# Rework of the last half-round: low-rank product accumulated chunk by chunk in PSUM, with scoring and transpose on 64 partitions

A Trainium2 kernel in raw Bass, reviewed for correctness before it was run.

## The reference

~~~python
import numpy as np
import jax
import jax.numpy as jnp
def _softmax(x, axis=-1):
    return jax.nn.softmax(x, axis=axis)
def _gelu(x):
    return jax.nn.gelu(x, approximate=True)
def _silu(x):
    return jax.nn.silu(x)
def _sigmoid(x):
    return jax.nn.sigmoid(x)
def _layernorm(x, axis=-1, eps=1e-05):
    m = jnp.mean(x, axis=axis, keepdims=True)
    v = jnp.var(x, axis=axis, keepdims=True)
    return (x - m) / jnp.sqrt(v + eps)
def _scatter_add(tgt, idx, src, axis=0):
    return tgt.at[idx].add(src)
def _segment_sum(src, seg, n):
    return jax.ops.segment_sum(src, seg, n)
kernel_name = 'mk_adaln_ffn_d2_seqx_r4_24f8ba'
def setup_inputs(seed: int=0):
    np.random.seed(seed)
    _w = jnp.asarray
    def _rec_inputs():
        import jax
        import jax.numpy as jnp
        _rk = jax.random.key(seed)
        x = -7.109e-05 + 0.9999 * jax.random.normal(jax.random.fold_in(_rk, 1), (64, 64, 1024), jnp.float32)
        _lenS = 64 - jax.random.randint(jax.random.fold_in(_rk, 7), (64,), 0, max(1, 64 // 4) + 1, jnp.int32)
        _lenS2 = 64 - jax.random.randint(jax.random.fold_in(_rk, 8), (64,), 0, max(1, 64 // 4) + 1, jnp.int32)
        itok_B_0_15 = jax.random.randint(jax.random.fold_in(_rk, 11), (64,), 0, 16, jnp.int32)
        itok_B_3_7 = jax.random.randint(jax.random.fold_in(_rk, 12), (64,), 3, 8, jnp.int32)
        return (x, itok_B_0_15, itok_B_3_7)
    x, itok_B_0_15, itok_B_3_7 = _rec_inputs()
    def _L0_cond_setup():
        import jax, jax.numpy as jnp
        import numpy as np
        NUM_CONDITIONS = 16
        IN_CH = 64
        OUT_CH = 64
        B = 64
        T = 1024
        key = jax.random.key(seed)
        k_x, k_w, k_c = jax.random.split(key, 3)
        x = jax.random.normal(k_x, (B, IN_CH, T), dtype=jnp.float32)
        bound = float(np.sqrt(6.0 / IN_CH))
        weights = jax.random.uniform(k_w, (NUM_CONDITIONS, IN_CH, OUT_CH), dtype=jnp.float32, minval=-bound, maxval=bound)
        condition = jax.random.randint(k_c, (B,), 0, NUM_CONDITIONS, dtype=jnp.int64)
        return {'x': x, 'weights': weights, 'condition': condition}
    _L0_cond_all = _L0_cond_setup()
    _L0_cond_in = {k: v for k, v in _L0_cond_all.items() if k in ('weights',)}
    del _L0_cond_all
    def _L0_ffn_setup():
        import jax, jax.numpy as jnp
        import numpy as np
        BATCH, TOK, DIM, OUT = (4, 512, 1024, 1024)
        E, R, TOP_K = (8, 16, 2)
        SCALING = 16.0 / R
        key = jax.random.key(seed)
        ks = jax.random.split(key, 6)
        return {'x': jax.random.normal(ks[0], (BATCH, TOK, DIM), dtype=jnp.float32), 'W_base': jax.random.normal(ks[1], (OUT, DIM), dtype=jnp.float32) / np.sqrt(DIM), 'b_base': jax.random.normal(ks[2], (OUT,), dtype=jnp.float32) * 0.01, 'W_gate': jax.random.normal(ks[3], (E, DIM), dtype=jnp.float32) * 0.01, 'A': jax.random.normal(ks[4], (E, R, DIM), dtype=jnp.float32) / np.sqrt(DIM), 'B': jax.random.normal(ks[5], (OUT, OUT // OUT * R * 0 + R), dtype=jnp.float32)[None].repeat(E, 0) * 0.0 + jax.random.normal(ks[5], (E, OUT, R), dtype=jnp.float32) * 0.02}
    _L0_ffn_all = _L0_ffn_setup()
    _L0_ffn_in = {k: v for k, v in _L0_ffn_all.items() if k in ('W_base', 'b_base', 'W_gate', 'A', 'B')}
    del _L0_ffn_all
    def _L1_cond_setup():
        import jax, jax.numpy as jnp
        import numpy as np
        MAX_LORAS, OUT, IN = (8, 1024, 1024)
        B, S = (4, 512)
        key = jax.random.key(seed)
        k1, k2, k3 = jax.random.split(key, 3)
        x = jax.random.normal(k1, (B, S, IN), dtype=jnp.float32)
        weight = jax.random.normal(k2, (MAX_LORAS, OUT, IN), dtype=jnp.float32) * 0.02
        adapter_ids = jax.random.randint(k3, (B,), 0, MAX_LORAS, dtype=jnp.int32)
        return {'x': x, 'weight': weight, 'adapter_ids': adapter_ids}
    _L1_cond_all = _L1_cond_setup()
    _L1_cond_in = {k: v for k, v in _L1_cond_all.items() if k in ('weight',)}
    del _L1_cond_all
    def _L1_ffn_setup():
        import jax, jax.numpy as jnp
        import numpy as np
        ALPHA = 32
        R = 16
        SCALING = ALPHA / R
        key = jax.random.key(seed)
        k1, k2, k3, k4 = jax.random.split(key, 4)
        B_, S, D = (4, 512, 1024)
        H, r, O = (8, R, 1024)
        x = jax.random.normal(k1, (B_, S, D), dtype=jnp.float32)
        A = jax.random.normal(k2, (H, r, D), dtype=jnp.float32) * 0.02
        Bm = jax.random.normal(k3, (H, O, r), dtype=jnp.float32) * 0.02
        Wr = jax.random.normal(k4, (H, D), dtype=jnp.float32) * 0.02
        br = jnp.zeros((H,), dtype=jnp.float32)
        return {'x': x, 'A': A, 'B': Bm, 'Wr': Wr, 'br': br}
    _L1_ffn_all = _L1_ffn_setup()
    _L1_ffn_in = {k: v for k, v in _L1_ffn_all.items() if k in ('A', 'B', 'Wr', 'br')}
    del _L1_ffn_all
    return {'x': x, 'itok_B_0_15': itok_B_0_15, 'itok_B_3_7': itok_B_3_7, 'L0_cond_weights': _L0_cond_in['weights'], 'L0_ffn_W_base': _L0_ffn_in['W_base'], 'L0_ffn_b_base': _L0_ffn_in['b_base'], 'L0_ffn_W_gate': _L0_ffn_in['W_gate'], 'L0_ffn_A': _L0_ffn_in['A'], 'L0_ffn_B': _L0_ffn_in['B'], 'L1_cond_weight': _L1_cond_in['weight'], 'L1_ffn_A': _L1_ffn_in['A'], 'L1_ffn_B': _L1_ffn_in['B'], 'L1_ffn_Wr': _L1_ffn_in['Wr'], 'L1_ffn_br': _L1_ffn_in['br']}
def reference(x, itok_B_0_15, itok_B_3_7, L0_cond_weights, L0_ffn_W_base, L0_ffn_b_base, L0_ffn_W_gate, L0_ffn_A, L0_ffn_B, L1_cond_weight, L1_ffn_A, L1_ffn_B, L1_ffn_Wr, L1_ffn_br):
    import jax
    import jax.numpy as jnp
    def _L0_cond_ref(x, weights, condition):
        import jax, jax.numpy as jnp
        import numpy as np
        NUM_CONDITIONS = 16
        IN_CH = 64
        OUT_CH = 64
        B = 64
        T = 1024
        W = weights[condition]
        return jnp.einsum('bct,bcd->bdt', x, W)
    def _L0_ffn_ref(x, W_base, b_base, W_gate, A, B):
        import jax, jax.numpy as jnp
        import numpy as np
        BATCH, TOK, DIM, OUT = (4, 512, 1024, 1024)
        E, R, TOP_K = (8, 16, 2)
        SCALING = 16.0 / R
        result = jnp.einsum('bnd,od->bno', x, W_base) + b_base
        logits = jnp.einsum('bnd,ed->bne', x, W_gate)
        probs = jax.nn.softmax(logits.astype(jnp.float32), axis=-1)
        top_p, top_i = jax.lax.top_k(probs, TOP_K)
        top_p = top_p / jnp.sum(top_p, axis=-1, keepdims=True)
        top_p = top_p.astype(x.dtype)
        route_w = jnp.sum(jax.nn.one_hot(top_i, E, dtype=x.dtype) * top_p[..., None], axis=-2)
        h = jnp.einsum('bnd,erd->bner', x, A)
        hw = h * route_w[..., None]
        delta = jnp.einsum('bner,eor->bno', hw, B)
        return result + delta * SCALING
    def _L1_cond_ref(x, weight, adapter_ids):
        import jax, jax.numpy as jnp
        import numpy as np
        MAX_LORAS, OUT, IN = (8, 1024, 1024)
        B, S = (4, 512)
        w = weight[adapter_ids]
        return jnp.einsum('bsi,boi->bso', x, w)
    def _L1_ffn_ref(x, A, B, Wr, br):
        import jax, jax.numpy as jnp
        import numpy as np
        ALPHA = 32
        R = 16
        SCALING = ALPHA / R
        H = A.shape[0]
        router_logits = jnp.einsum('bsd,hd->bsh', x, Wr) + br
        scores = H * jax.nn.softmax(router_logits, axis=-1)
        low = jnp.einsum('bsd,hrd->bshr', x, A)
        out = jnp.einsum('bshr,hor,bsh->bso', low, B, scores)
        return SCALING * out
    x = x + _L0_ffn_ref(_L0_cond_ref(x, L0_cond_weights, itok_B_0_15), L0_ffn_W_base, L0_ffn_b_base, L0_ffn_W_gate, L0_ffn_A, L0_ffn_B)
    x = x + _L1_ffn_ref(_L1_cond_ref(x, L1_cond_weight, itok_B_3_7), L1_ffn_A, L1_ffn_B, L1_ffn_Wr, L1_ffn_br)
    return x
_drawn_inputs = setup_inputs
def setup_inputs(seed=0):
    import zlib
    import numpy as np
    out = dict(_drawn_inputs(seed))
    spreads = {'L1_ffn_br': (0.0, 0.542)}
    factors = {'L0_ffn_b_base': 8.0}
    for name, (base, spread) in spreads.items():
        noise = np.random.default_rng([zlib.crc32(name.encode()), seed]).standard_normal(out[name].shape)
        drawn = base * np.exp(spread * noise) if base else spread * noise
        out[name] = jnp.asarray(drawn.astype(out[name].dtype))
    for name, factor in factors.items():
        out[name] = (out[name] * factor).astype(out[name].dtype)
    return out
~~~

## The kernel before

This version passed the check below.

Parts that the change does not touch are left out, as marked.

~~~python
from contextlib import ExitStack
import concourse.bass as bass
from concourse import mybir
F32 = mybir.dt.float32
F32R = mybir.dt.float32r
I32 = mybir.dt.int32
U32 = mybir.dt.uint32
ALU = mybir.AluOpType
ACT = mybir.ActivationFunctionType
AX = mybir.AxisListType
P = 128
SAMPLES = 64
CH = 64
D = 1024
KC = D // P
TOKENS = SAMPLES * CH
T = 512
ROUNDS = TOKENS // T
TILES = T // P
PER = T // CH
CONDS = 16
EXPERTS = 8
RANK = 16
HR = EXPERTS * RANK
HG = HR + EXPERTS
L1_SCALE = 16.0
UNITS = EXPERTS * KC
STAGE = KC
BANKS = 4
SLOTS = 3
HALF = KC // 2
WARM = 24
A, B = slice(0, T // 2), slice(T // 2, T)
ALL = slice(0, T)
def build(nc, x, x_turned, cond_ids, adapter_ids, w_cond, w0, g0, bias, b0, w1, ag1, b1, br, folded, out):
    with ExitStack() as ctx:
        def sb(name, shape, dt):
            return ctx.enter_context(nc.sbuf_tensor(name, shape, dt))
        def ps(name):
            return ctx.enter_context(nc.psum_tensor(name, [P, T], F32))
        def sem(name):
            return ctx.enter_context(nc.semaphore(name))
        w_hi = sb("w_hi", [P, KC, D], F32R)
        with nc.sbuf_tensor("w_raw", [P, KC, D], F32) as w_raw:
            pass
        w_lo = sb("w_lo", [P, KC, D], F32R)
        with nc.sbuf_tensor("g_raw", [P, KC, 2, HG], F32) as g_raw:
            pass
        g_hl = sb("g_hl", [P, KC, 2, HG], F32R)
        b0_hi = sb("b0_hi", [P, D], F32R)
        with nc.sbuf_tensor("b0_raw", [P, D], F32) as b0_raw:
            pass
        b0_lo = sb("b0_lo", [P, D], F32R)
        b1_hi = sb("b1_hi", [P, D], F32R)
        with nc.sbuf_tensor("b1_raw", [P, D], F32) as b1_raw:
            pass
        b1_lo = sb("b1_lo", [P, D], F32R)
        yT = sb("yT", [P, 2, KC, T], F32R)
        x_rows = sb("x_rows", [P, TILES, D], F32)
        with nc.sbuf_tensor("stage", [P, STAGE, D], F32) as stage:
            pass
        xT = sb("xT", [P, 4, HALF, T], F32)
        with nc.sbuf_tensor("ag1_raw", [P, KC, HG], F32) as ag1_raw:
            pass
        x1T = sb("x1T", [P, 2, KC, 2, CH], F32R)
        adapter = sb("adapter", [P, SLOTS, KC, 2, HG], F32R)
        hwT = sb("hwT", [P, 2, T], F32R)
        lwT = sb("lwT", [P, 2, T], F32R)
        wc = sb("wc", [P, TILES, P], F32)
        identity = sb("identity", [P, P], F32)
        hg = sb("hg", [P, TILES, HG], F32)
        lg = sb("lg", [P, TILES, HG], F32)
        rows = sb("rows", [P, TILES, HR], F32)
        low_hi = sb("low_hi", [P, HG], F32)
        low_lo = sb("low_lo", [P, HG], F32)
        bias_cols = sb("bias_cols", [P, KC], F32)
        br_rows = sb("br_rows", [P, EXPERTS], F32)
# ... lines 78 to 96 left out
        below1 = sb("below1", [P, TILES, EXPERTS], F32)
        exp1 = sb("exp1", [P, TILES, EXPERTS], F32)
        sum1 = sb("sum1", [P, TILES], F32)
        inv1 = sb("inv1", [P, TILES], F32)
        inv16 = sb("inv16", [P, TILES], F32)
        score = sb("score", [P, TILES, EXPERTS], F32)
        scratch = x_rows[0:1, 0, :]
        EE = EXPERTS * EXPERTS
        asks = scratch[:, 0:EXPERTS * SAMPLES].rearrange("p (e s) -> p e s", e=EXPERTS)
        lower = scratch[:, 512:512 + EE].rearrange("p (e j) -> p e j", e=EXPERTS)
        pairs = scratch[:, 576:576 + EE].rearrange("p (j e) -> p j e", j=EXPERTS)
        ids_f = scratch[:, 640:640 + SAMPLES]
        used = scratch[:, 704:712]
        used_before = scratch[:, 712:720]
        used_no = scratch[:, 720:728]
        plan_f = scratch[:, 728:737]
        not_first = scratch[:, 744:752]
        base_ps = [ps(f"base_ps{n}") for n in range(4)]
        mix_ps = [ps(f"mix_ps{n}") for n in range(2)]
        low_ps = ps("low_ps")
        out_ps = ps("out_ps")
        hg_banks = [mix_ps[0], mix_ps[1], low_ps, out_ps]
        low_banks = [low_ps, out_ps]
        ids_landed = sem("ids_landed")
        small_landed = sem("small_landed")
        ag1_landed = sem("ag1_landed")
        unit_landed = [sem(f"unit_landed{s}") for s in range(STAGE)]
        unit_done = sem("unit_done")
        unit_copied = sem("unit_copied")
        folded_lo = sem("folded_lo")
        folded_stored = [sem(f"folded_stored{p}") for p in range(2)]
# ... lines 128 to 152 left out
        main_done = sem("main_done")
        x1_done = sem("x1_done")
        x1T_hi_done = sem("x1T_hi_done")
        x1T_lo_done = sem("x1T_lo_done")
        low_done = sem("low_done")
        halves_summed = sem("halves_summed")
        lg_done = sem("lg_done")
        score_step = sem("score_step")
        exp1_done = sem("exp1_done")
        lwT_done = sem("lwT_done")
        lwT_hi_done = sem("lwT_hi_done")
        lwT_lo_done = sem("lwT_lo_done")
        out_done = sem("out_done")
        final_done = sem("final_done")
        PLAN_STEPS = 14
        ROUTE_STEPS = 20
        SCORE_STEPS = 8
        SIDES = KC + 1 + 4 + 1
        HALF0 = KC
        B0_SPLIT = HALF0 + 1
        HALF1 = B0_SPLIT
        def at(q, r, per, n=0):
            return 2 * per * q + (per * r + n)
        def every_other(q, r, per):
            return per * q + (per * (r // 2) + per)
        def adapters_in_use(eng):
            eng.wait_ge(plan_step, PLAN_STEPS)
            return eng.value_load(plan[0:1, EXPERTS:EXPERTS + 1], min_val=2, max_val=EXPERTS)
        def adapter_at(eng, n):
            return eng.value_load(plan[0:1, bass.ds(n, 1)], min_val=0, max_val=EXPERTS - 1)
        def first_adapter(eng):
            eng.wait_ge(ids_landed, 16)
            return eng.value_load(ids[0:1, SAMPLES:SAMPLES + 1], min_val=0, max_val=EXPERTS - 1)
        def chunk(r, n):
            return xT[:, (2 * r + n // HALF) % 4, n % HALF, :]
        def half_of(r, p):
            return (2 * r + p) % 4
        block = ctx.enter_context(nc.Block())
        @block.sync
        def _(sp):
            def load_unit(e, c):
                sp.dma_start(stage[:, c, :], w1[bass.ds(KC * e + c, 1), :, :].rearrange("a p n -> (a p) n")
                             ).then_inc(unit_landed[c], 16)
            def load_x(q, r):
                for t in range(TILES):
                    sp.dma_start(x_rows[:, t, :], x[bass.ds(at(q, r, TILES, t), 1), :, :].rearrange("a p n -> (a p) n")
                                 ).then_inc(x_landed, 16)
            def load_wc(q, r):
                for i in range(PER):
                    no = sp.value_load(ids[0:1, bass.ds(at(q, r, PER, i), 1)], min_val=0, max_val=CONDS - 1)
                    half = slice((i % 2) * CH, (i % 2 + 1) * CH)
                    sp.dma_start(wc[half, i // 2, half], w_cond[bass.ds(no, 1), :, :].rearrange("a p n -> (a p) n")
                                 ).then_inc(wc_landed, 16)
            def load_w(k, half, many=1):
                cols = slice(half * T, (half + 1) * T)
                sp.dma_start(w_raw[:, k:k + many, cols], w0[:, k:k + many, cols]
                             ).then_inc(w_landed[k if half == 0 else KC + k // 2], 16)
            def load_xT(q, r, p):
                h = half_of(r, p)
# ... lines 212 to 214 left out
            def store_out(q, r, pair, toks=ALL):
# ... lines 216 to 218 left out
                sp.dma_start(out[bass.ds(at(q, r, 4, pair), 1), :, :, toks].rearrange("a p k n -> (a p) k n"),
                             xT[:, h, two, toks]).then_inc(stored[h], 16)
            def iteration(q, r, l0=True, l1=True, ahead=True):
                if ahead:
                    sp.wait_ge(yT_done, at(q, r + 1, KC))
                    load_x(q, r + 1)
                    load_wc(q, r + 1)
# ... lines 226 to 228 left out
                if l1:
                    for pair in range(4):
                        store_out(q, r - 1, pair)
            sp.dma_start(ids[:, SAMPLES:], adapter_ids).then_inc(ids_landed, 16)
            sp.dma_start(ag1_raw[:, :, :].rearrange("p k n -> p (k n)"), ag1).then_inc(ag1_landed, 16)
            e = first_adapter(sp)
# ... lines 235 to 263 left out
            for h in range(4):
                sp.wait_ge(stored[h], 32 * ROUNDS // 2 + 32 + (32 if h >= 2 else 0))
        @block.tensor
        def _(pe):
# ... lines 268 to 271 left out
            def fold(n):
                for c in range(KC):
                    pe.wait_ge(unit_landed[c], 16 * n + 16)
                    pe.wait_ge(unit_copied, KC * n + c + 1)
                    for oc in range(KC):
                        mm = pe.matmul(base_ps[c % BANKS][:, 0:HG], stage[:, c, oc * P:(oc + 1) * P],
                                       ag1_raw[:, oc, :], start=(oc == 0), stop=(oc == KC - 1))
                    mm.then_inc(unit_done, 1)
            def mix(q, r, k):
                if k == 0:
                    pe.wait_ge(x_landed, at(q, r, 16 * TILES, 16 * TILES))
                    pe.wait_ge(wc_landed, at(q, r, 16 * PER, 16 * PER))
                if k >= 2:
                    pe.wait_ge(yT_lo_done, at(q, r, KC, k - 1))
                for t in range(TILES):
                    mm = pe.matmul(mix_ps[k % 2][:, t * P:(t + 1) * P], x_rows[:, t, k * P:(k + 1) * P], wc[:, t, :],
                                   start=True, stop=True, skip_group_check=True)
                mm.then_inc(yT_done, 1)
            def gates(q, r):
                for t in range(TILES):
# ... lines 292 to 294 left out
                    for k in range(KC):
                        if t == 0 and k in (0, KC - 1):
                            pe.wait_ge(yT_lo_done, at(q, r, KC, KC - 1 if k == 0 else KC))
                        pe.matmul(hg_banks[t][:, 0:2 * HG], yT[:, 0, k, tile], g_hl[:, k, :, :].rearrange("p h n -> p (h n)"),
                                  start=(k == 0), stop=False, skip_group_check=True)
                        mm = pe.matmul(hg_banks[t][:, 0:HG], yT[:, 1, k, tile], g_hl[:, k, 0, :],
                                       start=False, stop=(k == KC - 1), skip_group_check=True)
                    mm.then_inc(hg_done, 1)
            def base(q, r, half, k, toks=ALL):
                bank = ALL if toks == ALL else A
                for n in range(4):
                    if k == 0:
                        if half == 1:
                            pe.wait_ge(x1_done, at(q, r + (toks == B), KC, n + 1))
                        elif toks == B:
                            pe.wait_ge(x1_done, at(q, r, KC, HALF + n + 1))
                        elif half == 0 and (r >= 1 or not isinstance(q, int)):
                            pe.wait_ge(x1_done, at(q, r - 1, KC, HALF + n + 1))
                    cols = slice((HALF * half + n) * P, (HALF * half + n + 1) * P)
                    product(base_ps[n][:, bank], w_hi[:, k, cols], w_lo[:, k, cols], yT[:, 0, k, toks],
                            yT[:, 1, k, toks], k == 0, False)
            def delta(half, toks=ALL):
                bank = ALL if toks == ALL else A
                for n in range(4):
                    cols = slice((HALF * half + n) * P, (HALF * half + n + 1) * P)
                    product(base_ps[n][:, bank], b0_hi[:, cols], b0_lo[:, cols], hwT[:, 0, toks], hwT[:, 1, toks],
                            False, True).then_inc(main_done, 1)
            def make_low(q, r, i, banks):
                pe.wait_ge(adapter_landed[i % SLOTS], 16 * at(q, r, (3, 3, 2)[i % SLOTS], i // SLOTS + 1))
                pe.wait_ge(x1T_lo_done, at(q, r, 2 * PER, 2 * i + 2))
                if i >= 2:
                    pe.wait_ge(lg_done, at(q, r, PER, i - 1))
                bank = banks[i % 2]
                for k in range(KC):
                    mm = pe.matmul(bank[:, 0:2 * HG], x1T[:, i % 2, k, :, :].rearrange("p h n -> p (h n)"),
                                   adapter[:, i % SLOTS, k, :, :].rearrange("p h n -> p (h n)"),
                                   start=(k == 0), stop=(k == KC - 1))
                mm.then_inc(low_done, 1)
            def turn_hw(q, r):
                pe.wait_ge(route_step, at(q, r, ROUTE_STEPS, ROUTE_STEPS))
                for t in range(TILES):
                    mm = pe.transpose(mix_ps[0][:, t * P:(t + 1) * P], rows[:, t, :], identity[:, :])
                mm.then_inc(hwT_done, 1)
            def turn_lw(q, r, tiles=range(TILES)):
                pe.wait_ge(score_step, at(q, r, SCORE_STEPS, SCORE_STEPS))
                for t in tiles:
                    mm = pe.transpose(low_ps[:, t * P:(t + 1) * P], rows[:, t, :], identity[:, :])
                mm.then_inc(lwT_done, 1)
            def make_out(q, r, n, bank, free, toks=ALL):
                if n == 0:
                    pe.wait_ge(lwT_lo_done, at(q, r, 1, 1))
                if free:
                    pe.wait_ge(final_done, at(q, r, KC, KC + free))
                cols = slice(n * P, (n + 1) * P)
                product(bank, b1_hi[:, cols], b1_lo[:, cols], lwT[:, 0, toks], lwT[:, 1, toks], True, True
                        ).then_inc(out_done, 1)
            def iteration(q, r, l1=True, ahead=True, toks=ALL):
                first = isinstance(q, int) and r == 0
                if first:
# ... lines 354 to 397 left out
            with pe.Fori(0, (ROUNDS - 2) // 2) as q:
                for r in (1, 2):
                    iteration(q, r)
            last = ROUNDS - 1
            iteration(0, last, ahead=False, toks=A)
            for k in range(KC):
                base(0, last, 0, k, B)
                if 2 <= k < 2 + HALF:
                    if k < 4:
                        pe.wait_ge(final_done, KC * ROUNDS - 1 + k - 2)
                    make_low(0, last, k - 2, low_banks)
            delta(0, B)
            for k in range(KC):
                base(0, last, 1, k, B)
                if k == 1:
                    turn_lw(0, last, range(TILES // 2))
                for n in ((), (), (0,), (1, 2), (3, 4), (5, 6), (7,), ())[k]:
                    make_out(0, last, n, (out_ps, low_ps)[n % 2][:, A], max(n - 1, 0), A)
            delta(1, B)
            for i in range(HALF, PER):
                make_low(0, last, i, mix_ps)
            turn_lw(0, ROUNDS, range(TILES // 2, TILES))
            for n in range(KC):
                make_out(0, ROUNDS, n, base_ps[n % 4][:, A], max(n - 3, 0), B)
        @block.scalar
        def _(act):
            act.dma_start(ids[:, 0:SAMPLES], cond_ids).then_inc(small_landed, 16)
            act.dma_start(br_rows[:, :], br.partition_broadcast(P)).then_inc(small_landed, 16)
            act.dma_start(bias_cols[:, :], bias).then_inc(small_landed, 16)
            act.wait_ge(const_set, 5)
            act.activation(one_col[:, :], identity[:, 0:1], ACT.Exp)
            def take_unit(n, c, again):
                act.wait_ge(unit_done, KC * n + c + 1 + STAGE)
                if again:
                    act.wait_ge(folded_stored[c // HALF], 16 * n)
                if again or c >= 4:
                    act.wait_ge(folded_lo, KC * n + c - 3)
                act.copy(adapter[:, 0, c, 0, :], base_ps[c % BANKS][:, 0:HG])
                act.copy(hg[:, c % 4, :], base_ps[c % BANKS][:, 0:HG]).then_inc(unit_copied, 1)
            def take_adapter(n, e, again):
                for p in range(2):
                    half = slice(p * HALF, (p + 1) * HALF)
                    for c in range(p * HALF, (p + 1) * HALF):
                        take_unit(n, c, again)
                    act.wait_ge(folded_lo, KC * n + (p + 1) * HALF)
                    act.dma_start(folded[bass.ds(e, 1), :, half, :, :].rearrange("a p k h n -> (a p) k h n").bitcast(F32),
                                  adapter[:, 0, half, :, :].bitcast(F32)).then_inc(folded_stored[p], 16)
            def yT_high(q, r, k):
                act.wait_ge(yT_done, at(q, r, KC, k + 1))
                act.copy(yT[:, 0, k, :], mix_ps[k % 2][:, :]).then_inc(yT_hi_done, 1)
            def x1T_high(q, r, i):
                last = isinstance(q, int) and r == ROUNDS - 1
                if i == 0 or i == HALF and last:
                    act.wait_ge(x1_done, at(q, r + (i == HALF), KC, KC))
                act.wait_ge(low_done, at(q, r, PER, PER + i - 1))
                for p in range(2):
                    act.copy(x1T[:, i % 2, p * HALF:(p + 1) * HALF, 0, :], xT[:, half_of(r, p), :, i * CH:(i + 1) * CH]
                             ).then_inc(x1T_hi_done, 1)
            def score_exp(q, r, tiles=slice(0, TILES)):
                act.wait_ge(score_step, at(q, r, SCORE_STEPS, 3))
                act.activation(exp1[:, tiles, :], below1[:, tiles, :], ACT.Exp).then_inc(exp1_done, 1)
            def lwT_high(q, r, toks=ALL):
                act.wait_ge(lwT_done, at(q, r, 1, 1))
                act.copy(lwT[:, 0, toks], low_ps[:, toks]).then_inc(lwT_hi_done, 1)
            def iteration(q, r, l1=True, ahead=True):
                if l1:
                    x1T_high(q, r - 1, 0)
                    x1T_high(q, r - 1, 1)
                act.wait_ge(route_step, at(q, r, ROUTE_STEPS, 6))
                act.activation(top_exp[:, :, :], top_d[:, :, :], ACT.Exp).then_inc(top_exp_done, 1)
                if l1:
                    for i in range(2, PER):
                        x1T_high(q, r - 1, i)
                act.wait_ge(hwT_done, at(q, r, 1, 1))
                act.copy(hwT[:, 0, :], mix_ps[0][:, :]).then_inc(hwT_hi_done, 1)
                if l1:
                    score_exp(q, r - 1)
# ... lines 475 to 477 left out
                if l1:
                    lwT_high(q, r - 1)
                if ahead:
                    for k in range(2, KC):
                        yT_high(q, r + 1, k)
            e = first_adapter(act)
            take_adapter(0, e, False)
            total = adapters_in_use(act)
            with act.Fori(1, total) as n:
                e = adapter_at(act, n)
                take_adapter(n, e, True)
            for k in range(KC):
                yT_high(0, 0, k)
            iteration(0, 0, l1=False)
            with act.Fori(0, (ROUNDS - 2) // 2) as q:
                for r in (1, 2):
                    iteration(q, r)
            iteration(0, ROUNDS - 1, ahead=False)
            for p in range(2):
                for i in range(p * HALF, (p + 1) * HALF):
                    x1T_high(0, ROUNDS - 1, i)
                score_exp(0, ROUNDS - 1 + p, slice(2 * p, 2 * p + 2))
                lwT_high(0, ROUNDS - 1 + p, (A, B)[p])
        @block.vector
        def _(dve):
            for e in range(EXPERTS):
                last = dve.memset(expert_no[:, e:e + 1], float(e))
            last.then_inc(expert_no_set, 1)
            dve.memset(max1[:, :], 0.0).then_inc(low_done, PER)
            dve.memset(inv16[:, :], 0.0).then_inc(final_done, KC)
            dve.memset(top_inv[:, :], 0.0).then_inc(unit_done, STAGE)
            dve.memset(inv1[:, :], 0.0).then_inc(unit_copied, BANKS)
            for h in range(4):
                dve.memset(sum1[:, h:h + 1], 0.0).then_inc(stored[h], 32)
            def plan_after(instruction, step):
                instruction.then_inc(plan_step, 1)
                dve.wait_ge(plan_step, step)
            over_e = [1, EXPERTS, EXPERTS]
            e_rows = expert_no[0:1, :].unsqueeze(2).to_broadcast(over_e)
            e_cols = expert_no[0:1, :].unsqueeze(1).to_broadcast(over_e)
            dve.wait_ge(expert_no_set, 1)
# ... lines 519 to 540 left out
            def split(hi, lo, raw, landed, n):
                dve.wait_ge(landed, 16)
                dve.tensor_copy(hi, raw).then_inc(side_hi, 1)
                dve.wait_ge(side_hi, n + 1)
                dve.tensor_tensor(lo, raw, hi, ALU.subtract).then_inc(side_lo, 1)
            def yT_low(q, r, k):
                dve.wait_ge(yT_hi_done, at(q, r, KC, k + 1))
                dve.tensor_tensor(yT[:, 1, k, :], mix_ps[k % 2][:, :], yT[:, 0, k, :], ALU.subtract
                                  ).then_inc(yT_lo_done, 1)
            def copy_hg(q, r, t):
                dve.wait_ge(hg_done, at(q, r, TILES, t + 1))
                dve.reduce_sum(hg[:, t, :], hg_banks[t][:, 0:2 * HG].rearrange("p (h n) -> p n h", h=2), AX.X
                               ).then_inc(hg_copied, 1)
            def x1T_low(q, r, i):
                for p in range(2):
                    dve.wait_ge(x1T_hi_done, at(q, r, 2 * PER, 2 * i + p + 1))
                    half = slice(p * HALF, (p + 1) * HALF)
                    dve.tensor_tensor(x1T[:, i % 2, half, 1, :], xT[:, half_of(r, p), :, i * CH:(i + 1) * CH],
                                      x1T[:, i % 2, half, 0, :], ALU.subtract).then_inc(x1T_lo_done, 1)
            def routing(q, r):
                def after(n):
                    dve.wait_ge(route_step, at(q, r, ROUTE_STEPS, n))
                def step(instruction):
# ... lines 564 to 594 left out
                step(dve.tensor_tensor(rows[:, :, :].rearrange("p t (e k) -> p t e k", k=RANK),
                                       hg[:, :, 0:HR].rearrange("p t (e k) -> p t e k", k=RANK),
                                       route[:, :, :].unsqueeze(3).to_broadcast([P, TILES, EXPERTS, RANK]),
                                       ALU.mult))
            def sum_low(q, r, i, banks=low_banks):
                bank = banks[i % 2]
                mine = slice((i % 2) * CH, (i % 2 + 1) * CH)
                dve.wait_ge(low_done, at(q, r, PER, PER + i + 1))
                for part, name in enumerate((low_hi, low_lo)):
                    half = slice(part * CH, (part + 1) * CH)
                    dve.reduce_sum(name[mine, :], bank[half, 0:2 * HG].rearrange("p (h n) -> p n h", h=2), AX.X
                                   ).then_inc(halves_summed, 1)
                dve.wait_ge(halves_summed, at(q, r, 2 * PER, 2 * i + 2))
                dve.tensor_tensor(lg[mine, i // 2, :], low_hi[mine, :], low_lo[mine, :], ALU.add).then_inc(lg_done, 1)
            def score_after(q, r, n):
                dve.wait_ge(score_step, at(q, r, SCORE_STEPS, n))
            def score_logits(q, r, t0=0, t1=TILES):
                tiles = slice(t0, t1)
                over = [P, t1 - t0, EXPERTS]
                dve.wait_ge(lg_done, at(q, r - (t0 > 0), PER, t1 * PER // TILES))
                dve.tensor_tensor(logits1[:, tiles, :], lg[:, tiles, HR:HG],
                                  br_rows[:, :].unsqueeze(1).to_broadcast(over), ALU.add).then_inc(score_step, 1)
                score_after(q, r, 1)
                dve.reduce_max(max1[:, tiles], logits1[:, tiles, :], AX.X).then_inc(score_step, 1)
                score_after(q, r, 2)
                dve.tensor_tensor(below1[:, tiles, :], logits1[:, tiles, :],
                                  max1[:, tiles].unsqueeze(2).to_broadcast(over), ALU.subtract).then_inc(score_step, 1)
            def scoring(q, r, t0=0, t1=TILES):
                tiles = slice(t0, t1)
                over = [P, t1 - t0, EXPERTS]
                dve.wait_ge(exp1_done, at(q, r, 1, 1))
                dve.reduce_sum(sum1[:, tiles], exp1[:, tiles, :], AX.X).then_inc(score_step, 1)
                score_after(q, r, 4)
                dve.reciprocal(inv1[:, tiles], sum1[:, tiles]).then_inc(score_step, 1)
                score_after(q, r, 5)
                dve.tensor_scalar(inv16[:, tiles], inv1[:, tiles], L1_SCALE, None, ALU.mult).then_inc(score_step, 1)
                score_after(q, r, 6)
                dve.tensor_tensor(score[:, tiles, :], exp1[:, tiles, :], inv16[:, tiles].unsqueeze(2).to_broadcast(over),
                                  ALU.mult).then_inc(score_step, 1)
                score_after(q, r, 7)
                dve.tensor_tensor(rows[:, tiles, :].rearrange("p t (e k) -> p t e k", k=RANK),
                                  lg[:, tiles, 0:HR].rearrange("p t (e k) -> p t e k", k=RANK),
                                  score[:, tiles, :].unsqueeze(3).to_broadcast([P, t1 - t0, EXPERTS, RANK]),
                                  ALU.mult).then_inc(score_step, 1)
            def hwT_low(q, r):
                dve.wait_ge(hwT_hi_done, at(q, r, 1, 1))
                dve.tensor_tensor(hwT[:, 1, :], mix_ps[0][:, :], hwT[:, 0, :], ALU.subtract).then_inc(hwT_lo_done, 1)
            def lwT_low(q, r, toks=ALL):
                dve.wait_ge(lwT_hi_done, at(q, r, 1, 1))
                dve.tensor_tensor(lwT[:, 1, toks], low_ps[:, toks], lwT[:, 0, toks], ALU.subtract
                                  ).then_inc(lwT_lo_done, 1)
            def add_base(q, r, n, toks=ALL):
                bank = ALL if toks == ALL else A
                row = chunk(r, n)[:, toks]
                if n % HALF == 0:
                    dve.wait_ge(xT_landed[half_of(r, n // HALF)], every_other(q, r, 16))
                dve.wait_ge(main_done, at(q, r + (toks == B), KC, n + 1))
                dve.scalar_tensor_tensor(row, base_ps[n % HALF][:, bank], bias_cols[:, n:n + 1], row,
                                         ALU.add, ALU.add).then_inc(x1_done, 1)
            def final(q, r, n, bank, toks=ALL):
                row = chunk(r, n)[:, toks]
                dve.wait_ge(out_done, at(q, r + (toks == B), KC, n + 1))
                dve.tensor_tensor(row, row, bank, ALU.add).then_inc(final_done, 1)
            def iteration(q, r, l1=True, ahead=True, toks=ALL):
                copy_hg(q, r, 0)
                if l1:
                    x1T_low(q, r - 1, 0)
                copy_hg(q, r, 1)
                if l1:
                    x1T_low(q, r - 1, 1)
                copy_hg(q, r, 2)
                copy_hg(q, r, 3)
                routing(q, r)
                if l1:
                    for i in range(2, PER):
                        x1T_low(q, r - 1, i)
                        sum_low(q, r - 1, i - 2)
                hwT_low(q, r)
# ... lines 673 to 707 left out
            iteration(0, 0, l1=False)
            with dve.Fori(0, (ROUNDS - 2) // 2) as q:
                for r in (1, 2):
                    iteration(q, r)
            last = ROUNDS - 1
            iteration(0, last, ahead=False, toks=A)
            x1T_low(0, last, 0)
            x1T_low(0, last, 1)
            x1T_low(0, last, 2)
            sum_low(0, last, 0)
            x1T_low(0, last, 3)
            for i in range(1, HALF):
                sum_low(0, last, i)
            score_logits(0, last, 0, TILES // 2)
            for n in range(HALF):
                add_base(0, last, n, B)
            scoring(0, last, 0, TILES // 2)
            lwT_low(0, last, A)
            for n in range(KC):
                final(0, last, n, (out_ps, low_ps)[n % 2][:, A], A)
            for n in range(HALF, KC):
                add_base(0, last, n, B)
            for i in range(HALF, PER):
                x1T_low(0, last, i)
                if i >= HALF + 2:
                    sum_low(0, last, i - 2, mix_ps)
            sum_low(0, last, PER - 2, mix_ps)
            sum_low(0, last, PER - 1, mix_ps)
            score_logits(0, ROUNDS, TILES // 2, TILES)
            scoring(0, ROUNDS, TILES // 2, TILES)
            lwT_low(0, ROUNDS, B)
            for n in range(KC):
                final(0, last, n, base_ps[n % 4][:, A], B)
        @block.gpsimd
        def _(pool):
            pool.memset(identity[:, :], 0.0).then_inc(const_set, 1)
            pool.memset(wc[:, :, :], 0.0).then_inc(const_set, 2)
            pool.wait_ge(const_set, 3)
            pool.affine_select(out=identity[:, :], in_=identity[:, :], compare_op=ALU.not_equal, fill=1.0,
                               base=0, pattern=[[-1, P]], channel_multiplier=1).then_inc(const_set, 2)
            def low_of_adapter(n):
                for c in range(KC):
                    pool.wait_ge(unit_copied, KC * n + c + 1 + BANKS)
                    pool.tensor_tensor(adapter[:, 0, c, 1, :], hg[:, c % 4, :], adapter[:, 0, c, 0, :], ALU.subtract
                                       ).then_inc(folded_lo, 1)
            low_of_adapter(0)
            total = adapters_in_use(pool)
            with pool.Fori(1, total) as n:
                low_of_adapter(n)
            def load_adapter(q, r, i):
                e = pool.value_load(ids[0:1, bass.ds(at(q, r, PER, SAMPLES + i), 1)], min_val=0, max_val=EXPERTS - 1)
                if i >= SLOTS:
                    pool.wait_ge(low_done, at(q, r, PER, PER + i - SLOTS + 1))
                elif r >= 1 or not isinstance(q, int):
                    pool.wait_ge(low_done, at(q, r - 1, PER, PER + (7, 8, 6)[i]))
                pool.dma_start(adapter[:, i % SLOTS, :, :, :], folded[bass.ds(e, 1), :, :, :, :].rearrange("a p k h n -> (a p) k h n")
                             ).then_inc(adapter_landed[i % SLOTS], 16)
            def iteration(q, r, l0=True, l1=True):
                if l1:
                    for i in range(SLOTS, PER):
                        load_adapter(q, r - 1, i)
                if l0:
                    for i in range(SLOTS):
                        load_adapter(q, r, i)
            pool.wait_ge(g_landed, 16)
            pool.tensor_copy(g_hl[:, :, 0, :], g_raw[:, :, 1, :]).then_inc(g_split_hi, 1)
            pool.wait_ge(g_split_hi, 1)
            pool.tensor_tensor(g_hl[:, :, 1, :], g_raw[:, :, 1, :], g_hl[:, :, 0, :], ALU.subtract).then_inc(g_split, 1)
            for p in range(2):
                pool.wait_ge(folded_stored[p], 16 * total)
            pool.tensor_tensor(wait_col[:, :], identity[:, 0:1], identity[:, 0:1], ALU.add)
            iteration(0, 0, l1=False)
            with pool.Fori(0, (ROUNDS - 2) // 2) as q:
                for r in (1, 2):
                    iteration(q, r)
            iteration(0, ROUNDS - 1)
            iteration(0, ROUNDS, l0=False)
def unpack(got):
    got = got.reshape(ROUNDS, KC // 2, P, 2, T).transpose(0, 4, 1, 3, 2)
    return got.reshape(SAMPLES, CH, D)
def kernel(**inputs):
    import numpy as np
    import concourse.bacc as bacc
    from concourse.bass_utils import run_bass_kernel_spmd
    def get(name):
        return np.asarray(inputs[name])
    def chunked(a, columns):
        return a.reshape(KC, P, columns).transpose(1, 0, 2).reshape(P, KC * columns)
    g0 = np.concatenate([get("L0_ffn_A").reshape(HR, D), get("L0_ffn_W_gate")], axis=0)
    ag1 = np.concatenate([get("L1_ffn_A").reshape(HR, D), get("L1_ffn_Wr")], axis=0)
    w1 = get("L1_cond_weight").reshape(EXPERTS, KC, P, KC, P).transpose(0, 3, 2, 1, 4).reshape(UNITS, P, D)
    x_turned = get("x").reshape(ROUNDS, T, 2, HALF, P).transpose(0, 2, 4, 3, 1).reshape(2 * ROUNDS, P, HALF, T)
    arrays = {
        "x": get("x").reshape(TOKENS // P, P, D),
# ... lines 802 to 817 left out
    for name, a in arrays.items():
        a = np.ascontiguousarray(a)
        feed["in_" + name] = a
        args.append(nc.dram_tensor("in_" + name, a.shape, mybir.dt.from_np(a.dtype), kind="ExternalInput").ap())
    folded = nc.dram_tensor("folded", (EXPERTS, P, KC, 2, HG), F32R, kind="Internal").ap()
    out = nc.dram_tensor("out", (ROUNDS * KC // 2, P, 2, T), F32, kind="ExternalOutput").ap()
# ... lines 824 to 827 left out
~~~

## The change

The second half of the last round has no later work to hide behind, so the change shortens its chain. As each 128-row chunk of x1 is finished, it is split into high and low parts in the idle half of `yT`. The tensor engine at once adds that chunk's three products for all four samples into a two-bank PSUM tensor. All four adapters are resident, one of them over the finished `x_rows`. Scoring then reads the sums straight from PSUM on 64 partitions, and four small transposes feed the final product while filler transposes keep the tensor engine busy.

~~~diff
--- before.py
+++ after.py
@@ -29,8 +29,9 @@
 BANKS = 4
 SLOTS = 3
 HALF = KC // 2
 WARM = 24
+REST = 12
 A, B = slice(0, T // 2), slice(T // 2, T)
 ALL = slice(0, T)
 def build(nc, x, x_turned, cond_ids, adapter_ids, w_cond, w0, g0, bias, b0, w1, ag1, b1, br, folded, out):
     with ExitStack() as ctx:
@@ -55,8 +56,10 @@
         with nc.sbuf_tensor("b1_raw", [P, D], F32) as b1_raw:
             pass
         b1_lo = sb("b1_lo", [P, D], F32R)
         yT = sb("yT", [P, 2, KC, T], F32R)
+        with nc.sbuf_tensor("adapter_more", [P, KC, 2, HG], F32R) as adapter_more:
+            pass
         x_rows = sb("x_rows", [P, TILES, D], F32)
         with nc.sbuf_tensor("stage", [P, STAGE, D], F32) as stage:
             pass
         xT = sb("xT", [P, 4, HALF, T], F32)
@@ -111,9 +114,11 @@
         used_no = scratch[:, 720:728]
         plan_f = scratch[:, 728:737]
         not_first = scratch[:, 744:752]
         base_ps = [ps(f"base_ps{n}") for n in range(4)]
-        mix_ps = [ps(f"mix_ps{n}") for n in range(2)]
+        mix_both = ctx.enter_context(nc.psum_tensor("mix_both", [P, 2, T], F32))
+        mix_ps = [mix_both[:, n, :] for n in range(2)]
+        low_tail = mix_both[:, :, :].rearrange("p b (s n) -> p (b s) n", n=T // 2)
         low_ps = ps("low_ps")
         out_ps = ps("out_ps")
         hg_banks = [mix_ps[0], mix_ps[1], low_ps, out_ps]
         low_banks = [low_ps, out_ps]
@@ -163,8 +168,14 @@
         lwT_hi_done = sem("lwT_hi_done")
         lwT_lo_done = sem("lwT_lo_done")
         out_done = sem("out_done")
         final_done = sem("final_done")
+        tail_landed = [sem(f"tail_landed{s}") for s in range(HALF)]
+        tail_hi_done = sem("tail_hi_done")
+        tail_lo_done = sem("tail_lo_done")
+        tail_low_done = sem("tail_low_done")
+        tail_step = sem("tail_step")
+        TAIL_STEPS = 7
         PLAN_STEPS = 14
         ROUTE_STEPS = 20
         SCORE_STEPS = 8
         SIDES = KC + 1 + 4 + 1
@@ -186,8 +197,9 @@
         def chunk(r, n):
             return xT[:, (2 * r + n // HALF) % 4, n % HALF, :]
         def half_of(r, p):
             return (2 * r + p) % 4
+        tail_adapter = [adapter_more[:, :, :, :], adapter[:, 1, :, :, :], adapter[:, 2, :, :, :], adapter[:, 0, :, :, :]]
         block = ctx.enter_context(nc.Block())
         @block.sync
         def _(sp):
             def load_unit(e, c):
@@ -329,8 +341,28 @@
                     mm = pe.matmul(bank[:, 0:2 * HG], x1T[:, i % 2, k, :, :].rearrange("p h n -> p (h n)"),
                                    adapter[:, i % SLOTS, k, :, :].rearrange("p h n -> p (h n)"),
                                    start=(k == 0), stop=(k == KC - 1))
                 mm.then_inc(low_done, 1)
+            def tail_low(n):
+                pe.wait_ge(tail_lo_done, n + 1)
+                for i in range(HALF):
+                    if n == 0:
+                        pe.wait_ge(tail_landed[i], 16)
+                    row = low_tail[0:CH, i, 0:HG]
+                    mine = slice(i * CH, (i + 1) * CH)
+                    x_hi, x_lo = yT[:, 0, n, mine], yT[:, 1, n, mine]
+                    a_hi, a_lo = tail_adapter[i][:, n, 0, :], tail_adapter[i][:, n, 1, :]
+                    pe.matmul(row, x_hi, a_lo, start=(n == 0 and i % 2 == 0), stop=False, skip_group_check=True)
+                    pe.matmul(row, x_hi, a_hi, start=False, stop=False, skip_group_check=True)
+                    mm = pe.matmul(row, x_lo, a_hi, start=False, stop=(n == KC - 1), skip_group_check=True)
+                if n == KC - 1:
+                    mm.then_inc(tail_low_done, 1)
+            def turn_tail():
+                pe.wait_ge(tail_step, TAIL_STEPS)
+                for i in range(HALF):
+                    at_col = (HALF + i) * CH
+                    mm = pe.transpose(low_ps[:, at_col:at_col + CH], rows[0:CH, i, :], identity[0:CH, 0:CH])
+                mm.then_inc(lwT_done, 1)
             def turn_hw(q, r):
                 pe.wait_ge(route_step, at(q, r, ROUTE_STEPS, ROUTE_STEPS))
                 for t in range(TILES):
                     mm = pe.transpose(mix_ps[0][:, t * P:(t + 1) * P], rows[:, t, :], identity[:, :])
@@ -412,12 +444,16 @@
                 if k == 1:
                     turn_lw(0, last, range(TILES // 2))
                 for n in ((), (), (0,), (1, 2), (3, 4), (5, 6), (7,), ())[k]:
                     make_out(0, last, n, (out_ps, low_ps)[n % 2][:, A], max(n - 1, 0), A)
+                if k >= HALF:
+                    tail_low(k - HALF)
             delta(1, B)
-            for i in range(HALF, PER):
-                make_low(0, last, i, mix_ps)
-            turn_lw(0, ROUNDS, range(TILES // 2, TILES))
+            for n in range(HALF, KC):
+                tail_low(n)
+            for _ in range(REST):
+                pe.transpose(out_ps[:, 0:P], identity[:, :], identity[:, :])
+            turn_tail()
             for n in range(KC):
                 make_out(0, ROUNDS, n, base_ps[n % 4][:, A], max(n - 3, 0), B)
         @block.scalar
         def _(act):
@@ -445,15 +481,17 @@
             def yT_high(q, r, k):
                 act.wait_ge(yT_done, at(q, r, KC, k + 1))
                 act.copy(yT[:, 0, k, :], mix_ps[k % 2][:, :]).then_inc(yT_hi_done, 1)
             def x1T_high(q, r, i):
-                last = isinstance(q, int) and r == ROUNDS - 1
-                if i == 0 or i == HALF and last:
-                    act.wait_ge(x1_done, at(q, r + (i == HALF), KC, KC))
+                if i == 0:
+                    act.wait_ge(x1_done, at(q, r, KC, KC))
                 act.wait_ge(low_done, at(q, r, PER, PER + i - 1))
                 for p in range(2):
                     act.copy(x1T[:, i % 2, p * HALF:(p + 1) * HALF, 0, :], xT[:, half_of(r, p), :, i * CH:(i + 1) * CH]
                              ).then_inc(x1T_hi_done, 1)
+            def tail_high(n):
+                act.wait_ge(x1_done, at(0, ROUNDS, KC, n + 1))
+                act.copy(yT[:, 0, n, A], chunk(ROUNDS - 1, n)[:, B]).then_inc(tail_hi_done, 1)
             def score_exp(q, r, tiles=slice(0, TILES)):
                 act.wait_ge(score_step, at(q, r, SCORE_STEPS, 3))
                 act.activation(exp1[:, tiles, :], below1[:, tiles, :], ACT.Exp).then_inc(exp1_done, 1)
             def lwT_high(q, r, toks=ALL):
@@ -492,13 +530,19 @@
             with act.Fori(0, (ROUNDS - 2) // 2) as q:
                 for r in (1, 2):
                     iteration(q, r)
             iteration(0, ROUNDS - 1, ahead=False)
-            for p in range(2):
-                for i in range(p * HALF, (p + 1) * HALF):
-                    x1T_high(0, ROUNDS - 1, i)
-                score_exp(0, ROUNDS - 1 + p, slice(2 * p, 2 * p + 2))
-                lwT_high(0, ROUNDS - 1 + p, (A, B)[p])
+            for i in range(HALF):
+                x1T_high(0, ROUNDS - 1, i)
+            score_exp(0, ROUNDS - 1, slice(0, TILES // 2))
+            for n in range(HALF):
+                tail_high(n)
+            lwT_high(0, ROUNDS - 1, A)
+            for n in range(HALF, KC):
+                tail_high(n)
+            act.wait_ge(tail_step, 3)
+            act.activation(exp1[0:CH, :, :], below1[0:CH, :, :], ACT.Exp).then_inc(exp1_done, 1)
+            lwT_high(0, ROUNDS, B)
         @block.vector
         def _(dve):
             for e in range(EXPERTS):
                 last = dve.memset(expert_no[:, e:e + 1], float(e))
@@ -650,8 +694,37 @@
                     dve.wait_ge(xT_landed[half_of(r, n // HALF)], every_other(q, r, 16))
                 dve.wait_ge(main_done, at(q, r + (toks == B), KC, n + 1))
                 dve.scalar_tensor_tensor(row, base_ps[n % HALF][:, bank], bias_cols[:, n:n + 1], row,
                                          ALU.add, ALU.add).then_inc(x1_done, 1)
+            def tail_low(n):
+                dve.wait_ge(tail_hi_done, n + 1)
+                dve.tensor_tensor(yT[:, 1, n, A], chunk(ROUNDS - 1, n)[:, B], yT[:, 0, n, A], ALU.subtract
+                                  ).then_inc(tail_lo_done, 1)
+            def tail_scoring():
+                four = [CH, HALF, EXPERTS]
+                def after(n):
+                    dve.wait_ge(tail_step, n)
+                dve.wait_ge(tail_low_done, 1)
+                dve.tensor_tensor(logits1[0:CH, :, :], low_tail[0:CH, :, HR:HG],
+                                  br_rows[0:CH, :].unsqueeze(1).to_broadcast(four), ALU.add).then_inc(tail_step, 1)
+                after(1)
+                dve.reduce_max(max1[0:CH, :], logits1[0:CH, :, :], AX.X).then_inc(tail_step, 1)
+                after(2)
+                dve.tensor_tensor(below1[0:CH, :, :], logits1[0:CH, :, :],
+                                  max1[0:CH, :].unsqueeze(2).to_broadcast(four), ALU.subtract).then_inc(tail_step, 1)
+                dve.wait_ge(exp1_done, at(0, ROUNDS, 1, 1))
+                dve.reduce_sum(sum1[0:CH, :], exp1[0:CH, :, :], AX.X).then_inc(tail_step, 1)
+                after(4)
+                dve.reciprocal(inv1[0:CH, :], sum1[0:CH, :]).then_inc(tail_step, 1)
+                after(5)
+                dve.scalar_tensor_tensor(score[0:CH, :, :], exp1[0:CH, :, :], L1_SCALE,
+                                         inv1[0:CH, :].unsqueeze(2).to_broadcast(four), ALU.mult, ALU.mult
+                                         ).then_inc(tail_step, 1)
+                after(6)
+                dve.tensor_tensor(rows[0:CH, :, :].rearrange("p t (e k) -> p t e k", k=RANK),
+                                  low_tail[0:CH, :, 0:HR].rearrange("p t (e k) -> p t e k", k=RANK),
+                                  score[0:CH, :, :].unsqueeze(3).to_broadcast([CH, HALF, EXPERTS, RANK]),
+                                  ALU.mult).then_inc(tail_step, 1)
             def final(q, r, n, bank, toks=ALL):
                 row = chunk(r, n)[:, toks]
                 dve.wait_ge(out_done, at(q, r + (toks == B), KC, n + 1))
                 dve.tensor_tensor(row, row, bank, ALU.add).then_inc(final_done, 1)
@@ -721,21 +794,22 @@
             score_logits(0, last, 0, TILES // 2)
             for n in range(HALF):
                 add_base(0, last, n, B)
             scoring(0, last, 0, TILES // 2)
+            for n in range(2):
+                tail_low(n)
             lwT_low(0, last, A)
+            for n in range(2, HALF):
+                tail_low(n)
             for n in range(KC):
                 final(0, last, n, (out_ps, low_ps)[n % 2][:, A], A)
+            add_base(0, last, HALF, B)
+            add_base(0, last, HALF + 1, B)
             for n in range(HALF, KC):
-                add_base(0, last, n, B)
-            for i in range(HALF, PER):
-                x1T_low(0, last, i)
-                if i >= HALF + 2:
-                    sum_low(0, last, i - 2, mix_ps)
-            sum_low(0, last, PER - 2, mix_ps)
-            sum_low(0, last, PER - 1, mix_ps)
-            score_logits(0, ROUNDS, TILES // 2, TILES)
-            scoring(0, ROUNDS, TILES // 2, TILES)
+                tail_low(n)
+                if n + 2 < KC:
+                    add_base(0, last, n + 2, B)
+            tail_scoring()
             lwT_low(0, ROUNDS, B)
             for n in range(KC):
                 final(0, last, n, base_ps[n % 4][:, A], B)
         @block.gpsimd
@@ -780,9 +854,17 @@
             with pool.Fori(0, (ROUNDS - 2) // 2) as q:
                 for r in (1, 2):
                     iteration(q, r)
             iteration(0, ROUNDS - 1)
-            iteration(0, ROUNDS, l0=False)
+            load_adapter(0, ROUNDS - 1, SLOTS)
+            for i in range(HALF):
+                e = pool.value_load(ids[0:1, 2 * SAMPLES - HALF + i:2 * SAMPLES - HALF + i + 1], min_val=0, max_val=EXPERTS - 1)
+                if i == 0:
+                    pool.wait_ge(yT_done, KC * ROUNDS)
+                else:
+                    pool.wait_ge(low_done, at(0, ROUNDS - 1, PER, PER + i + 1))
+                pool.dma_start(tail_adapter[i], folded[bass.ds(e, 1), :, :, :, :].rearrange("a p k h n -> (a p) k h n")
+                               ).then_inc(tail_landed[i], 16)
 def unpack(got):
     got = got.reshape(ROUNDS, KC // 2, P, 2, T).transpose(0, 4, 1, 3, 2)
     return got.reshape(SAMPLES, CH, D)
 def kernel(**inputs):
~~~

## The check

The check is the build for the chip, then a run in the instruction-level simulator with its race detector on. The run must end, and the outputs must be finite and agree with the reference within bounds. The ways it can end:

A. it passes
B. a data race: two accesses to the same memory (SBUF, PSUM or DRAM) that nothing orders, a PSUM bank conflict among them
C. a semaphore race: a wait that different increments can meet, or an increment or clear that is not ordered with a wait and can change what the wait sees
D. deadlock or hang: instructions wait on each other for ever, whether the build finds the cycle, the simulator stops, or the run times out
E. NaN or inf turns up in an output or on the way
F. wrong values: finite, but they differ from the reference by more than the check allows
G. a read of memory that was never written or still holds another tile's data, or an access out of bounds
H. the build refuses the kernel: no space, an operand or instruction that the hardware rules do not allow, or a check of the builder such as low-precision accumulation
I. the chip stops the program with an error

## The review, before the run

**`adapter_more` over `x_rows`.** The new tensor needs 8·2·136·4 = 8704 bytes per partition and is freed before `x_rows` (16384 bytes) takes the same place, so peak space does not grow. The last readers of `x_rows` are the round-7 mixes, which bring `yT_done` to 64. The load waits `pool.wait_ge(yT_done, KC * ROUNDS)`, which is 64. The planning scratch in `x_rows` is long dead. Safe.

**Adapter slots.** Round 7 uses slots 0, 1, 2, 0 for samples 0 to 3.
- `low_done` starts at 8 and holds 64 after round 6.
- `load_adapter(0, ROUNDS - 1, SLOTS)` waits for 65.
- The tail loads into slots 1, 2, 0 wait for 66, 67, 68, which are samples 1, 2 and 3 done.
- Nothing waits for `low_done` above 68.
- The ids index 124+i equals the old 56+64+4+i.
- Each `tail_landed[i]` has one DMA and one wait for 16.

**`yT` half A.** `tail_high(n)` waits `x1_done` ≥ 65+n, given only by `add_base(0, last, n, B)`. That waits on `main_done`, raised by the tensor engine after the gates and the half-A base. Every old reader of columns A is therefore finished. The base matmuls still running read only columns B. `tail_low` on the vector engine follows `tail_hi_done`, which also orders its read of the chunk it wrote itself.

**Deadlock.** The vector engine issues `tail_low` 0 to 3 before the half-A finals, and the tensor engine needs them at k = 4 to 7. The finals need `make_out` 0 to 7, the last at k = 6, whose preceding tail waits need only `tail_lo_done` ≤ 2. `lwT_high(…, A)` sits after `tail_high` 0 to 3, whose condition holds before `turn_lw`. After `delta(1, B)`, `add_base` 4 and 5 run, then `tail_low(4)`, `add_base` 6 and so on, always behind available data. The loop closes.

**Counts.**
- `tail_step` rises seven times. The waits 1, 2, 3, 4, 5, 6 and `TAIL_STEPS` match each step.
- `exp1_done`, `lwT_done`, `lwT_hi_done` and `lwT_lo_done` reach 9, as `at(0, ROUNDS, 1, 1)` asks.
- `out_done` and `final_done` keep their old totals.

**PSUM.** `mix_both` takes banks 4 and 5, and the total stays eight. Each `low_tail` row is 136 columns at a 256 stride, so no matmul crosses a bank.

The start flag is `n == 0 and i % 2 == 0`. By the Trainium skill's PSUM page, a first matmul clears the written bits of the whole 2 KiB bank over the written quadrants. The odd sample's first write with `start=False` therefore overwrites, and later chunks add. No other start touches these banks until `tail_low_done`.

The old users of the banks (`turn_hw`, `hwT_high`, `hwT_low` and `copy_hg` among them) precede `tail_lo_done` ≥ 1. Filler transposes write `out_ps` only after `tail_lo_done` ≥ 8, later than `final(6)` in vector order. `turn_tail` writes `low_ps[:, B]` after `final(7)` by the same wait. Each vector instruction has one PSUM operand.

**Layout.** Sample 4+i sits at yT columns 64i, in row block i of `low_tail` and `rows`, and is transposed to columns 256+64i. That matches `lwT[:, :, B]`. The transpose is [64,128] with a 64×64 identity to [128,64]. `HALF` equals `TILES`, so `max1`, `sum1` and `inv1` shapes agree. `rows` and `below1` are rewritten only after their half-A readers have signalled.

**Numerics.** The lo·lo term is dropped, which is second-order small. The score is exp·16·inv, the same factor as before.

**Least trust.** The odd rows that start without `start=True` deserve the least trust. If the zero region were only the output columns, columns 256 to 391 of `mix_ps[0]` would add to the stale `turn_hw` result. The documented rule says otherwise. Next come float32r matmuls with 64 output partitions, a width not seen elsewhere in the shown code. The same page mentions float32r in its measurements of narrow outputs, and the output starts at partition 0 with an even count. Last, `mix_ps` entries are now access patterns, but every shown use slices them.

Chances: A 83%, B 4%, C 1%, D 2%, E 1%, F 4%, G 1%, H 4%, I 0%.

Forecast: A

## The result

The version passed the check. It also gave the right result on a Trainium2 chip.

## Which parts matter

Each of these was run through the same check:

- the change without its part at lines 654 to 784 (from `def final(q, r, n, bank, toks=ALL):`) of the kernel before: deadlocked ("DeadlockException: Deadlock detected! / simulate(): machine quiescent with 14 timeline(s) still parked — deadlock: /   core 0 I-1004: parked on SemWait { wait: SyncWait { sync_type: semaphore, id: 174, ant_name: Some("final_done"), wait_mode: sem_ge_imm, wait_value: Some(70), wait_reg: None }, receive_overhead_ns: 0 }")

## Why

The last half-round now runs as a chain across the scalar, vector and tensor engines. Five places carry the risk.

**Progress of the loop.** In the tensor engine's k loop, `make_out` 3 and 4 and then `tail_low(0)` come at k = 4. `make_out` 5 and 6 and `tail_low(1)` come at k = 5, and `make_out` 7 at k = 6. In the vector program, `tail_low` 0 to 3 stand before the first `final(..., A)`. So for n = 0 to 3 `pe.wait_ge(tail_lo_done, n + 1)` needs vector work that stands before the finals, and the scalar engine's `tail_high` behind it, while the finals need no `make_out` call that stands behind a `tail_lo_done` wait above 2.

The run without lines 654 to 784 removes the vector and Pool sides of this. The tensor engine then issues `make_out` 0 to 4 and reaches `tail_low(0)`, which wants `tail_lo_done` 1, and nothing raises it. The finals lie later in the vector order than the work that would have raised it. They stop after 0 to 4.

`final_done` starts at 8, stands at 64 after seven rounds and ends at 69. The message shows a waiter parked on 70. `make_out` 7 also asks for 70, but it lies beyond the tensor engine's stopping point. The number fits a store of rows 4 and 5, whose wait line is not printed.

**Accumulation.** Tail samples 0 and 1 (samples 4 and 5 of the round) share one bank of `mix_both`, tail samples 2 and 3 the other. The flag is `start=(n == 0 and i % 2 == 0)`. The Trainium skill's page "PSUM — Partial Sum Buffer" says a first matmul clears the written bits of the whole bank over the written quadrants. The odd sample's first write therefore overwrites, and later chunks add. With `start=(n == 0)`, sample 1 would clear sample 0's bits, and sample 0's chunk 1 would overwrite chunk 0: finite wrong values (not run).

**Adapters.** `pool.wait_ge(low_done, at(0, ROUNDS - 1, PER, PER + i + 1))` is 66, 67, 68 for slots 1, 2, 0, which held samples 1, 2, 3 of round 7's first half. One less would let a load overwrite a slot still being read (not run). `adapter_more` shares space with `x_rows`; `pool.wait_ge(yT_done, KC * ROUNDS)` is 64, reached by the last mix of round 7.

**`yT` columns A.** `tail_high(n)` waits for `x1_done` 65 + n, which follows `main_done` from `delta(0, B)`. The tensor engine's base products over columns A come before that in its order. The base products still to come read columns B only.

**The finished chunk in `xT`.** The scalar engine reads columns B in `tail_high`; `dve.wait_ge(tail_hi_done, n + 1)` stands in the vector program before the `final(..., B)` that overwrites them.

The totals also agree. `tail_step` rises seven times against `TAIL_STEPS = 7`, and the `lwT` and `exp1` semaphores reach 9.

What stays open: the one reduced run shows only that the program deadlocks when the vector and Pool parts are left out together. It isolates neither the start flag nor any single wait, and it does not print what the tensor engine was parked on. The effect of `REST` is untested. Some loop lines are left out, so the ordering of the gates and of the stores rests on the pass of the whole.

## On a chip

A simulator pass alone leaves open whether the silicon's written bits behave as modelled for two groups in one bank on 64 partitions. The PSUM page describes the quadrant rule and the collision error, and this version also gave the right result on a chip. The printed result gives no timings, so whether the filler transposes help is unknown.

## The review in hindsight

The forecast was right. Two steps decided it. The first was the count that `make_out` 7 sits at k = 6, "whose preceding tail waits need only `tail_lo_done` ≤ 2". The second was the reading of the start flag against the whole-bank zero region. The reduced run fits the first step: with the vector and Pool parts removed, `final_done` stops at 69 by the count above, and the message shows a wait for 70 that never ends.

It put least trust in the odd rows that begin without a start flag and stated what a narrower zero region would do; the pass and the chip run are consistent with its reading.

One small gap: it did not name the chunk in `xT` as a buffer that the scalar engine reads and `final(..., B)` later overwrites. `dve.wait_ge(tail_hi_done, n + 1)` closes that, since it precedes the final in vector order.

## What to carry to other kernels

When a producer's work is spliced into a consumer's loop on another engine, write the program orders of all engines in the chain side by side and check that no wait needs work that itself waits for something behind that wait; the run with the vector and Pool parts left out ended with a waiter parked on 70, which fits the count of 69 read from the orders. When two accumulation groups are open at once in one PSUM bank and quadrant, only the first matmul issued there may carry the start flag, and the groups need disjoint columns. When one tensor is placed over another, find the last reader or writer of the old one on each engine and the wait that covers it by number.
